# A change to a kernel

A Trainium2 kernel in raw Bass. Each change is traced through the code before it is run; then its result is given, and at the end why.

## The inputs

The reference program's inputs, by name, type and shape:

~~~text
x: float32 [16, 256, 256]
ctx_1024: float32 [16, 77, 256]
L0_attn_w_qkv: float32 [768, 256]
L0_attn_w_out: float32 [256, 256]
L0_attn_b_out: float32 [256]
L0_xattn_Wq: float32 [256, 256]
L0_xattn_bq: float32 [256]
L0_xattn_Wk: float32 [256, 256]
L0_xattn_bk: float32 [256]
L0_xattn_Wv: float32 [256, 256]
L0_xattn_bv: float32 [256]
L0_ffn_ln1_weight: float32 [256]
L0_ffn_ln1_bias: float32 [256]
L0_ffn_ln2_weight: float32 [256]
L0_ffn_ln2_bias: float32 [256]
L0_ffn_qkv_weight: float32 [384, 256]
L0_ffn_proj_weight: float32 [256, 256]
L0_ffn_router_weight: float32 [8, 256]
L0_ffn_moe_w1: float32 [8, 256, 512]
L0_ffn_moe_w2: float32 [8, 512, 256]
~~~

## The kernel

This version passes the check below. Parts that the changes do not touch are left out, as marked.

~~~python
from contextlib import ExitStack
import numpy as np
import concourse.bass as bass
from concourse import mybir
F32 = mybir.dt.float32
F32R = mybir.dt.float32r
BF16 = mybir.dt.bfloat16
I32 = mybir.dt.int32
U32 = mybir.dt.uint32
ALU = mybir.AluOpType
ACT = mybir.ActivationFunctionType
AX = mybir.AxisListType.X
P = 128
B, N, D = 16, 256, 256
TOKENS = B * N
C = D // P
T = N // P
HD = 16
CTX = 77
H, KV = 16, 4
REP = H // KV
# ... lines 22 to 27 left out
BLK = P // B
# ... lines 29 to 33 left out
LOW = -1e38
BIG = 3.4028234663852886e38
class Steps:
    def __init__(self, eng, sem):
        self.eng, self.sem, self.base, self.n = eng, sem, 0, 0
    def mark(self, ins):
        ins.then_inc(self.sem, 1)
        self.n += 1
        return self.base + self.n
    def need(self, value):
        self.eng.wait_ge(self.sem, value)
    def need_apart(self, value):
        wait_apart(self.eng, self.sem, value)
    def chain(self, ins):
        self.need(self.mark(ins))
    def repeat(self, count, per):
        entry = self.base + self.n
        with self.eng.Fori(0, count) as j:
            self.base, self.n = j * per + entry, 0
            yield j
            assert self.n == per, f"{self.n} steps a turn"
        self.base, self.n = entry + count * per, 0
def wait(eng, sem, value):
    if not isinstance(value, int) or value > 0:
        eng.wait_ge(sem, value)
def wait_apart(eng, sem, value):
    eng.wait_ge(sem, value)
    eng.nop(nofuse=True)
def bcast(ap, shape):
    return ap.to_broadcast(shape)
class Batch:
# ... lines 65 to 69 left out
    def there(self):
        return not isinstance(self.n, int) or 0 <= self.n < B
def upto(n):
    return min(n, B) if isinstance(n, int) else n
class Memory:
    def __init__(self, nc, stack, prefix):
        self.nc, self.stack, self.prefix = nc, stack, prefix
    def sb(self, name, shape, dt=F32):
        return self.stack.enter_context(self.nc.sbuf_tensor(f"{self.prefix}_{name}", shape, dt))
    def ps(self, name, shape):
        return self.stack.enter_context(self.nc.psum_tensor(f"{self.prefix}_{name}", shape, F32))
    def sem(self, name):
        return self.stack.enter_context(self.nc.semaphore(f"{self.prefix}_{name}"))
def split_products(nc, out, pairs, start=True, stop=True):
    for i, ((a_hi, a_lo), (b_hi, b_lo)) in enumerate(pairs):
        nc.tensor.matmul(out, a_hi, b_hi, start=(start and i == 0), stop=False)
        nc.tensor.matmul(out, a_hi, b_lo, start=False, stop=False)
        ins = nc.tensor.matmul(out, a_lo, b_hi, start=False, stop=(stop and i == len(pairs) - 1))
    return ins
def layer_norm_stats(steps, nc, rows, stats, mv, to_pool):
    k = rows.shape[1]
    for t in range(k):
        last = steps.mark(nc.vector.bn_stats(stats[:, t, :], rows[:, t, :]))
    steps.need_apart(last)
    for t in range(k):
        ins = nc.vector.bn_aggr(mv[:, t, :], stats[:, t, :])
        if t < k - 1:
            steps.mark(ins)
    ins.then_inc(to_pool, 1)
def context_keys(nc, mem_all, dram, const, kept):
# ... lines 100 to 159 stand in the diff
                        nc.scalar.activation(kept[name + "_hi"][:, cs, :], whole[name][:, cs, :], ACT.Copy)\
# ... lines 161 to 178 stand in the diff
                        nc.vector.tensor_tensor(kept[name + "_lo"][:, cs, :], whole[name][:, cs, :],
                                                kept[name + "_hi"][:, cs, :].bitcast(F32), ALU.subtract).then_inc(weights_split, 1)
                dve.wait_ge(weights_split, C + 1)
# ... lines 182 to 204 stand in the diff
def two_attentions(nc, mem_all, dram, const, kept, keep):
    with ExitStack() as stack:
        m = Memory(nc, stack, "at")
        w_qkv_hi, w_out_hi, b_out, w_v, b_v = (kept[n] for n in ("w_qkv_hi", "w_out_hi", "b_out", "w_v", "b_v"))
        w_qkv_lo, w_out_lo = kept["w_qkv_lo"], kept["w_out_lo"]
        qk, k_bias, weights_in = kept["qk"], kept["k_bias"], kept["weights_in"]
        resid, x2_out = keep["resid"], keep["x2_out"]
        x_t = kept["x_t"]
        x_hi = [m.sb(f"x_hi{i}", [P, C, N], F32R) for i in range(2)]
        x_lo = [m.sb(f"x_lo{i}", [P, C, N], F32R) for i in range(2)]
        x_tok = [m.sb(f"x_tok{i}", [P, T, D]) for i in range(2)]
        e_q, r_q = m.sb("e_q", [P, C * N]), m.sb("r_q", [P, C * N])
        e_k, r_k = m.sb("e_k", [P, T, D]), m.sb("r_k", [P, T, D])
        q = [m.sb(f"q{i}", [P, C, N]) for i in range(2)]
        k = [m.sb(f"k{i}", [P, T, D]) for i in range(2)]
        v = [m.sb(f"v{i}", [P, T, C, P + 1]) for i in range(2)]
        kv_sum = m.sb("kv_sum", [P, C, P + P // HD])
# ... lines 222 to 244 left out
        p_sum = p_x1 = m.ps("p_sum_x1", [P, C, N])
        p_q = p_s = m.ps("p_q_s", [P, C, N])
        p_kv = [m.ps(f"p_kv{t}", [P, 2 * D]) for t in range(T)]
        p_num = [m.ps("p_num_v", [P, 2 * D]), m.ps("p_num_p", [P, 2 * D])]
        p_v, p_p = p_num
        p_out = p_att = m.ps("p_out_att", [P, 2, D])
        p_o = m.ps("p_o", [P, T, D])
        x_t_in = kept["x_t_in"]
        x_tok_in, ctx_in = ([m.sem(f"{n}{i}") for i in range(2)] for n in ("x_tok_in", "ctx_in"))
        s_ready, var_ready, var_done, rstd_ready = (
            [m.sem(f"{n}{i}") for i in range(2)] for n in ("s_ready", "var_ready", "var_done", "rstd_ready"))
        (ones_set, q_mm, kv_mm, sum_mm, num_mm, out_mm, q_exp, kv_act, att_mm, q_ready, k_ready, diag_ready, att_ready, att_high, att_split, x_high,
         x_split,
         bias_added, x1_ready, x1_bv_ready, x1_t_mm, s_mm, p_t_mm, v_mm, o_mm, x1_t_ready, sc_ready, exp_done,
         prob_t_ready, xv_ready, x2_ready, mean_scaled, shift_ready, own_var_step, x2_scale_ready, dve_step) = (m.sem(n) for n in (
             "ones_set", "q_mm", "kv_mm", "sum_mm", "num_mm", "out_mm", "q_exp", "kv_act", "att_mm", "q_ready", "k_ready",
             "diag_ready", "att_ready", "att_high", "att_split", "x_high", "x_split", "bias_added", "x1_ready", "x1_bv_ready", "x1_t_mm", "s_mm", "p_t_mm", "v_mm",
             "o_mm", "x1_t_ready", "sc_ready", "exp_done", "prob_t_ready", "xv_ready", "x2_ready", "mean_scaled", "shift_ready", "own_var_step", "x2_scale_ready", "dve_step"))
        def pipeline(step, repeat):
            for b in range(-1, 4):
                step(Batch(b // 2, b % 2))
            for j in repeat(B // 2 - 3):
                step(Batch(j + 2, 0))
                step(Batch(j + 2, 1))
            for b in range(B - 2, B + 3):
# ... lines 270 to 275 left out
        with nc.Block() as block:
            @block.sync
            def _(sp):
                def load_x_t(k):
                    wait(sp, x_split, k.n - 1)
                    sp.dma_start(x_t[k.par][:, :, :], dram["x_t"][:, :, bass.ds(k.n * N, N)]).then_inc(x_t_in[k.par], 16)
                def load_later_weights():
                    for name in ("ln1_w", "ln1_b", "ln2_w", "ln2_b"):
                        sp.dma_start(keep[name][:, :], dram[name]).then_inc(keep["weights_in"], 16)
                    for name in ("w_qkv2", "w_router"):
                        sp.dma_start(keep[name][:, :, :], dram[name]).then_inc(keep["weights_in"], 16)
                    for half in range(2):
                        sp.dma_start(keep["w_proj"][half * P // 2:(half + 1) * P // 2, :, :], dram["w_proj"])\
                          .then_inc(keep["weights_in"], 16)
                def load_experts(k):
                    sp.dma_start(keep["w1"][:, k.n:k.n + 1, :], dram["moe_w1_rows"][:, k.n:k.n + 1, :])\
                      .then_inc(keep["experts_in"], 16)
                    sp.dma_start(keep["w2"][:, 2 * k.n:2 * k.n + 2, :], dram["moe_w2_rows"][:, 2 * k.n:2 * k.n + 2, :])\
                      .then_inc(keep["experts_in"], 16)
                def load_rows(k):
                    if k.off(2).there:
                        load_x_t(k.off(2))
                    wait(sp, s_ready[0], k.n - 1)
                    sp.dma_start(x_tok[k.par][:, :, :], dram["x_rows"][:, bass.ds(k.n * T, T), :])\
                      .then_inc(x_tok_in[k.par], 16)
                def load_context(k):
                    wait(sp, v_mm, k.n - 1)
                    sp.dma_start(ctx_b[k.par][:, :, :], dram["ctx_t"][:, :, bass.ds(k.n * CTX, CTX)])\
                      .then_inc(ctx_in[k.par], 16)
                    load_experts(k)
                def place_rows(k):
                    sp.wait_ge(x2_ready, k.n + 1)
                    sp.wait_ge(x2_scale_ready, k.n + 1)
                    for t in range(T):
                        sp.dma_start(resid[bass.ds(k.n * BLK + t * (BLK // T), BLK // T), :, :], x2[k.par][:, t, :])\
                          .then_inc(x2_out[k.par], 16)
                for n in range(2):
                    load_rows(Batch(0, n))
                    load_context(Batch(0, n))
                load_later_weights()
                for n in range(2, B + 4):
                    if n < B:
                        load_rows(Batch(n // 2, n % 2))
                    if n >= 4:
                        place_rows(Batch((n - 4) // 2, n % 2))
                    if n < B:
                        load_context(Batch(n // 2, n % 2))
            @block.gpsimd
            def _(pool):
# ... lines 325 to 328 left out
                def root(which, turns):
                    wait_apart(pool, var_ready[which], turns)
                    nc.gpsimd.tensor_scalar(var[which][:, :], mv[which][:, :, 1], EPS, None, ALU.add).then_inc(var_done[which], 1)
                    pool.wait_ge(var_done[which], turns)
                    nc.gpsimd.tensor_tensor(rstd[which][:, :], var[which][:, :], const["minus_half"][:, 0:T], ALU.pow)\
# ... lines 334 to 338 left out
                def step(k):
                    ahead, nxt, pre, old = k.off(2), k.off(1), k.off(-1), k.off(-2)
                    if pre.there:
# ... lines 342 to 344 left out
                        nc.gpsimd.tensor_tensor(x1_bv[pre.par][:, :, :], x1[pre.par][:, :, :],
                                                bcast(b_v[:, :].unsqueeze(1), [P, T, D]), ALU.add).then_inc(x1_bv_ready, 1)
                    if nxt.there:
                        pool.wait_ge(x_tok_in[nxt.par], nxt.turn * 16 + 16)
                        nc.gpsimd.tensor_tensor(x_tok[nxt.par][:, :, :], x_tok[nxt.par][:, :, :],
                                                bcast(b_out[:, :].unsqueeze(1), [P, T, D]), ALU.add).then_inc(bias_added, 1)
                    if ahead.there:
                        x_low(ahead)
                    if old.there:
                        root(1, old.n + 1)
                        pool.wait_ge(rstd_ready[1], old.n + 1)
                        nc.gpsimd.tensor_tensor(scaled_mean[:, :], mv[1][:, :, 0], rstd[1][:, :], ALU.mult).then_inc(mean_scaled, 1)
                        nc.gpsimd.tensor_tensor(own_var[:, :], mv[1][:, :, 1], rstd[1][:, :], ALU.mult).then_inc(own_var_step, 1)
                        wait_apart(pool, mean_scaled, old.n + 1)
                        nc.gpsimd.tensor_scalar(shift[:, :], scaled_mean[:, :], -1.0, None, ALU.mult).then_inc(shift_ready, 1)
                        done = old.n * 3
                        pool.wait_ge(own_var_step, done + 1)
                        nc.gpsimd.tensor_tensor(own_var[:, :], own_var[:, :], rstd[1][:, :], ALU.mult).then_inc(own_var_step, 1)
                        wait_apart(pool, own_var_step, done + 2)
                        nc.gpsimd.tensor_scalar(own_var[:, :], own_var[:, :], EPS, None, ALU.add).then_inc(own_var_step, 1)
                        pool.wait_ge(own_var_step, done + 3)
                        wait(pool, x2_out[old.par], old.turn * T * 16)
                        nc.gpsimd.tensor_tensor(x2[old.par][:, :, D], own_var[:, :], const["minus_half"][:, 0:T], ALU.pow)\
# ... lines 368 to 371 left out
            def _(act):
# ... lines 373 to 377 left out
                def kv_features(k, t):
# ... lines 379 to 384 left out
                    nc.scalar.activation(v[k.par][:, t, :, 0:P], p_kv[t][:, D:2 * D].rearrange("p (c e) -> p c e", c=C),
                                         ACT.Copy).then_inc(kv_act, 1)
                def high_x(k):
                    act.wait_ge(x_t_in[k.par], k.turn * 16 + 16)
                    wait(act, kv_mm, (k.n - 1) * T)
                    nc.scalar.activation(x_hi[k.par][:, :, :], x_t[k.par][:, :, :], ACT.Copy).then_inc(x_high, 1)
                def high_att(k):
                    act.wait_ge(att_mm, k.n + 1)
                    wait(act, out_mm, k.n)
                    nc.scalar.activation(att_hi[:, :, :], p_att[:, :, :], ACT.Copy).then_inc(att_high, 1)
                def x1_t_copy(k):
                    act.wait_ge(x1_t_mm, k.n + 1)
                    wait(act, s_mm, k.n)
                    nc.scalar.activation(x1_t[:, :, :], p_x1[:, :, :], ACT.Copy).then_inc(x1_t_ready, 1)
# ... lines 399 to 404 left out
                def prob_t_copy(k):
                    act.wait_ge(p_t_mm, k.n + 1)
                    wait(act, o_mm, k.n)
                    nc.scalar.activation(prob_t[:, :, :], p_p[0:CTX, 0:T * P].rearrange("p (t n) -> p t n", t=T),
                                         ACT.Copy).then_inc(prob_t_ready, 1)
                def xv_copy(k):
                    act.wait_ge(v_mm, k.n + 1)
                    nc.scalar.activation(xv[:, :], p_v[0:CTX, 0:D], ACT.Copy).then_inc(xv_ready, 1)
                def normalise_and_store(k):
                    wait(act, x2_out[k.par], k.turn * T * 16)
                    act.wait_ge(shift_ready, k.n + 1)
                    for t in range(T):
                        ins = nc.scalar.activation(x2[k.par][:, t, 0:D], s[1][:, t, :], ACT.Identity,
                                                   bias=shift[:, t:t + 1], scale=rstd[1][:, t:t + 1])
# ... lines 419 to 443 left out
            def _(dve):
                steps = Steps(dve, dve_step)
                def q_combine(k):
                    dve.wait_ge(q_exp, k.n + 1)
                    wait(dve, num_mm, k.n - 1)
                    nc.vector.scalar_tensor_tensor(q[k.par][:, :, :].rearrange("p c n -> p (c n)"), e_q[:, :], 1.0, r_q[:, :],
                                                   ALU.min, ALU.add).then_inc(q_ready, 1)
                def k_combine(n):
                    dve.wait_ge(kv_act, n.n * T + T)
                    wait(dve, sum_mm, n.n - 1)
                    nc.vector.scalar_tensor_tensor(k[n.par][:, :, :], e_k[:, :, :], 1.0, r_k[:, :, :],
                                                   ALU.min, ALU.add).then_inc(k_ready, 1)
# ... lines 456 to 464 left out
                        ins = nc.vector.tensor_scalar(kv_sum[:, c, P:], const["head_mask"][:, :], p_sum[:, c, P:P + 1],
                                                      None, ALU.mult)
# ... lines 467 to 521 left out
                def scores(n):
# ... lines 523 to 528 left out
                    nc.vector.tensor_scalar(top[:, :], top[:, :], -1.0, None, ALU.mult).then_inc(sc_ready, 1)
# ... lines 530 to 553 left out
            def _(pe):
                def project_q(n):
# ... lines 556 to 558 left out
                    for o in range(C):
                        cols = slice(o * P, (o + 1) * P)
# ... lines 561 to 629 left out
                        ins = nc.tensor.transpose(p_p[0:CTX, t * P:(t + 1) * P], prob[:, t, :], const["identity"][:, :])
# ... lines 631 to 675 left out
class Banks:
    def __init__(self, m, name, banks, order):
        self.banks = banks
        self.full = [m.sem(f"{name}_full{i}") for i in range(len(banks))]
        self.free = [m.sem(f"{name}_free{i}") for i in range(len(banks))]
# ... lines 681 to 685 left out
    def fill(self, pe, *what):
# ... lines 687 to 692 left out
    def read(self, eng, *what):
        self.wait_full(eng, *what)
        bank, _ = self.turn(*what)
        return self.banks[bank], self.free[bank]
    def wait_read(self, eng, *what):
        bank, turn = self.turn(*what)
        eng.wait_ge(self.free[bank], turn + 1)
class Region:
    def __init__(self, nc, start, kbytes):
        self.nc, self.start, self.end = nc, start, start + kbytes * 1024
    def place(self, name, kbyte, shape, dt=F32):
        offset = self.start + int(kbyte * 1024)
# ... lines 705 to 710 left out
class ExpertWeights:
    def __init__(self, nc, m, keep, w1_hi, w2_hi):
# ... lines 713 to 716 left out
        self.high_made = {n: m.sem(f"{n}_high") for n in ("w1", "w2")}
        self.split = {n: m.sem(f"{n}_split") for n in ("w1", "w2")}
    def make_high(self, name, e):
        rows = slice(e * self.per[name], (e + 1) * self.per[name])
        self.nc.scalar.activation(self.high[name][:, rows, :], self.keep[name][:, rows, :], ACT.Copy).then_inc(self.high_made[name], 1)
# ... lines 722 to 726 left out
def second_half(nc, dram, const, keep):
    with ExitStack() as stack:
# ... lines 729 to 737 left out
        with nc.Block() as block:
            @block.sync
            def _(sp):
                moe["sync"](sp)
            @block.gpsimd
            def _(pool):
                attention["gpsimd"](pool)
                moe["gpsimd"](pool)
            @block.scalar
            def _(act):
                attention["scalar"](act)
                moe["scalar"](act)
            @block.vector
            def _(dve):
                attention["vector"](dve)
                moe["vector"](dve)
            @block.tensor
            def _(pe):
                attention["tensor"](pe)
                moe["tensor"](pe)
# ... lines 758 to 763 left out
def batch_axis_attention(nc, m, dram, const, keep, weights, early):
    HALF = P // 2
    w_qkv, w_proj, w_router, ln1_w, ln1_b, ln2_w, ln2_b = (
        keep[n] for n in ("w_qkv2", "w_proj", "w_router", "ln1_w", "ln1_b", "ln2_w", "ln2_b"))
    prefix, ones, ident_b, hidden_keys, own_kv = (const[n] for n in ("prefix", "ones", "ident_b", "hidden_keys", "own_kv"))
# ... lines 769 to 813 left out
    s = {n: m.sem(n) for n in names}
    keep["keep_done"] = s["keep_done"]
    def gpsimd_program(pool):
        done = s["pool_const"]
        nc.gpsimd.iota(experts[:, :], [[1, E]], base=0, channel_multiplier=0,
                       allow_small_or_imprecise_dtypes=True).then_inc(done, 1)
        nc.gpsimd.iota(segments[:, :], [[SEGMENT, E]], base=0, channel_multiplier=0,
                       allow_small_or_imprecise_dtypes=True).then_inc(done, 1)
# ... lines 822 to 825 left out
        nc.gpsimd.iota(tail_no[:, :], [[0, 1]], base=2 * TOKENS, channel_multiplier=1,
                       allow_small_or_imprecise_dtypes=True).then_inc(done, 1)
        nc.gpsimd.iota(tile_no[:, :], [[1, MOE_TILES]], base=0, channel_multiplier=0,
                       allow_small_or_imprecise_dtypes=True).then_inc(done, 1)
        nc.gpsimd.iota(tokens[:, :], [[1, TILES]], base=0, channel_multiplier=TILES,
                       allow_small_or_imprecise_dtypes=True).then_inc(done, 1)
# ... lines 832 to 834 left out
        steps = Steps(pool, s["pool_step"])
        def root(g):
# ... lines 837 to 839 left out
            steps.chain(nc.gpsimd.tensor_tensor(rstd_h[:, :], var[:, :], const["minus_half"][:, :], ALU.pow))
            steps.chain(nc.gpsimd.tensor_tensor(mean[:, :], mv_h[:, :, 0], rstd_h[:, :], ALU.mult))
            nc.gpsimd.tensor_scalar(shift_h[:, :], mean[:, :], -1.0, None, ALU.mult).then_inc(s["h_rstd"], 1)
# ... lines 843 to 845 left out
        def residual(g):
            pool.wait_ge(s["h_ready"], 2 * g + 2)
            for i in range(2):
                rows = resid[:, g * NI + 2 * i:g * NI + 2 * i + 2, 0:D]
                nc.gpsimd.tensor_tensor(rows, rows, h_rows[:, 2 * i:2 * i + 2, :], ALU.add).then_inc(s["keep_done"], 1)
# ... lines 851 to 863 left out
    def scalar_program(act):
        act.wait_ge(keep["weights_in"], 128)
        act.wait_ge(keep["experts_in"], 32 * B)
        for e in early[:2]:
            weights.make_high("w1", e)
        for par in range(2):
            act.wait_ge(x2_out[par], B // 2 * T * 16)
# ... lines 871 to 878 left out
        def second_rows(g):
# ... lines 880 to 884 left out
            for u in range(NI):
                ins = nc.scalar.activation(xh2[g % SENDS][:, u, 0:D], h_rows[:, u, :], ACT.Identity,
                                           bias=shift_h[:, u:u + 1], scale=rstd_h[:, u:u + 1])
# ... lines 888 to 921 left out
        def values(g, j):
# ... lines 923 to 926 left out
            nc.scalar.activation(v_diag[g % 2][:, 4 * j:4 * j + 4, :], bank[:, :].rearrange("p (b n) -> p b n", n=P),
                                 ACT.Copy).then_inc(free, 1)
        def outputs(g, y):
# ... lines 930 to 933 left out
            nc.scalar.activation(o_t[:, :, y, :].rearrange("p r (t b) -> p b r t", b=BLK),
                                 bank[:, :].rearrange("p (b r t) -> p b r t", b=BLK, r=REP), ACT.Copy).then_inc(free, 1)
# ... lines 936 to 979 left out
    def vector_program(dve):
        steps = Steps(dve, s["dve_step"])
# ... lines 982 to 985 left out
        def keys(g):
# ... lines 987 to 991 left out
            for ip in range(2):
                src = bank[:, ip * P:(ip + 1) * P].rearrange("p (t b) -> p b t", b=BLK).unsqueeze(2)
# ... lines 994 to 998 left out
        def values(g):
# ... lines 1000 to 1003 left out
            for ip in range(2):
                src = bank[:, 256 + ip * P:256 + (ip + 1) * P].rearrange("p (t b) -> p b t", b=BLK).unsqueeze(2)
# ... lines 1006 to 1023 left out
        def normalise_prob(g, i):
# ... lines 1025 to 1027 left out
            nc.vector.tensor_tensor(prob[i][:, :, :], prob[i][:, :, :],
                                    bcast(rec[i][:, :].unsqueeze(2), [P, 32, B]), ALU.mult).then_inc(s["prob_ready"], 1)
        added = {}
        def add(g, i):
# ... lines 1032 to 1088 left out
        for par in range(2):
            dve.wait_ge(x2_out[par], B // 2 * T * 16)
# ... lines 1091 to 1120 left out
    def tensor_program(pe):
# ... lines 1122 to 1147 left out
        def scores(g):
# ... lines 1149 to 1154 left out
            for b2 in range(BLK // 2):
                for ip in range(2):
                    cols = slice((b2 * 2 + ip) * HALF, (b2 * 2 + ip + 1) * HALF)
# ... lines 1158 to 1256 left out
def experts(nc, m, dram, const, keep, weights):
    count, experts, segments, one_e, tile_no = (keep[n] for n in ("count", "experts", "segments", "one_e", "tile_no"))
    n_tiles, up_to, before = m.sb("n_tiles", [P, E]), m.sb("up_to", [P, E]), m.sb("before", [P, E])
# ... lines 1260 to 1286 left out
    s = {n: m.sem(n) for n in names}
    xm_in = [m.sem(f"xm_in{i}") for i in range(2)]
    ym_out = [m.sem(f"ym_out{i}") for i in range(2)]
# ... lines 1290 to 1300 left out
    var_ready, var_done, rstd_ready, shift_ready, out_ready, sum_mm, sum_read = (
        m.sem(n) for n in ("var_ready", "var_done", "rstd_ready", "shift_ready", "out_ready", "sum_mm", "sum_read"))
    SETS = len(keep["banks"]) // 2
    y_in = [m.sem(f"y_in{j}") for j in range(len(TURNS))]
    out_stored = m.sem("out_stored")
# ... lines 1306 to 1309 left out
    def end_sync(sp):
        for par in range(2):
            sp.wait_ge(ym_out[par], 16 * (LAST // 2 + 1 - par))
# ... lines 1313 to 1328 left out
                nc.tensor.matmul(sums(j, h), const["identity"][:, :], keep["resid"][:, pair_of(j, h), 0:D], start=True, stop=False)
# ... lines 1330 to 1334 left out
                ins = nc.tensor.matmul(sums(j, h), const["identity"][:, :], y_rows[:, 0, pair_of(j, h), :], start=False, stop=True)
# ... lines 1336 to 1347 left out
            nc.gpsimd.tensor_tensor(en_rstd[par][:, 0:wide], en_var[par][:, 0:wide], const["minus_half"][:, 0:wide], ALU.pow)\
              .then_inc(rstd_ready, 1)
    def end_vector(dve, steps):
        V = nc.vector
        def move_mean(j):
# ... lines 1353 to 1355 left out
            V.scalar_tensor_tensor(en_shift[par][:, 0:wide], en_mv[par][:, 0:wide, 0], -1.0, en_rstd[par][:, 0:wide],
                                   ALU.mult, ALU.mult).then_inc(shift_ready, 1)
# ... lines 1358 to 1374 left out
    def end_scalar(act):
        for j, (first, wide) in enumerate(TURNS):
            par = j % 2
            act.wait_ge(shift_ready, j + 1)
            for t in range(wide):
                ins = nc.scalar.activation(out_rows[:, first + t, :], y_rows[:, 0, first + t, :], ACT.Identity,
                                           bias=en_shift[par][:, t:t + 1], scale=en_rstd[par][:, t:t + 1])
# ... lines 1382 to 1404 left out
    def sync_program(sp):
        store_tails(sp, 0, E // 2)
        sp.wait_ge(s["tails_out"], 16 * E)
        for i in range(SENDS):
            sp.wait_ge(keep["scattered"][i], (GROUPS + SENDS - 1 - i) // SENDS * NI * 2 * 16)
        sp.wait_ge(s["table_ready"], 1)
        def load(t, par):
            row = sp.value_load(first_i[0:1, bass.ds(t, 1)], min_val=0, max_val=E * SEGMENT - P)
            wait(sp, s["x_mm"], t - 1)
            wait(sp, s["token_ready"], t - 1)
            sp.dma_start(xm[par][:, :], dram["dispatched"][bass.ds(row, P), :]).then_inc(xm_in[par], 16)
# ... lines 1416 to 1436 left out
    def scalar_program(act):
        store_tails(act, E // 2, E)
        act.wait_ge(keep["keep_done"], GROUPS * 2)
        def x_copy(t, par):
            act.wait_ge(s["x_mm"], t + 1)
            wait(act, s["x_split"], t - 1)
            for c in range(C):
                ins = nc.scalar.activation(xm_t[par][:, c, :], p_x[:, c, :], ACT.Identity,
                                           bias=keep["ln2_b"][:, c:c + 1], scale=keep["ln2_w"][:, c:c + 1])
# ... lines 1446 to 1450 left out
        def hid_high(t, par):
            wait(act, s["y_mm"], t - 1)
            for half, cs in enumerate(HALVES):
                act.wait_ge(s["t_mm"], 2 * t + half + 1)
                nc.scalar.activation(hid_hi[par][:, cs, :], p_t[half], ACT.Copy).then_inc(s["hid_high"], 1)
# ... lines 1456 to 1459 left out
        def step(turn, t, par, more=True):
# ... lines 1461 to 1469 left out
    def vector_program(dve):
        V = nc.vector
        steps = Steps(dve, s["dve_step"])
# ... lines 1473 to 1499 left out
        def gates_and_homes(t, par):
            dve.wait_ge(s["token_ready"], t + 1)
            steps.chain(V.tensor_tensor(hit[:, :], token[par][:, 1:3],
                                        bcast(expert_f[:, bass.ds(t, 1)], [P, 2]), ALU.is_equal))
            steps.mark(V.tensor_tensor(hit_gate[:, :], hit[:, :], token[par][:, 3:5], ALU.mult))
            steps.chain(V.scalar_tensor_tensor(home_f[par][:, :], hit[:, 1:2], float(TOKENS), token[par][:, 0:1],
                                               ALU.mult, ALU.add))
            V.tensor_tensor(gate[par][:, :], hit_gate[:, 0:1], hit_gate[:, 1:2], ALU.add)\
# ... lines 1508 to 1519 left out
        def split_hidden(t, par):
            wait(dve, s["y_mm"], t - 1)
            for half, cs in enumerate(HALVES):
# ... lines 1523 to 1525 left out
        def y_gated(turn, t, par):
            wait(dve, ym_out[par], turn * 16)
            dve.wait_ge(s["home_ready"], t + 1)
            steps.mark(V.tensor_copy(home[par][:, :], home_f[par][:, :]))
            dve.wait_ge(s["y_mm"], t + 1)
            V.tensor_scalar(ym[par], p_y[par][:, 0:D], gate[par][:, 0:1], None, ALU.mult)\
# ... lines 1532 to 1543 left out
        def step(turn, t, par, more=True):
# ... lines 1545 to 1557 left out
    def tensor_program(pe):
        def turn_x(turn, t, par):
            pe.wait_ge(xm_in[par], turn * 16 + 16)
            wait(pe, s["x_ready"], t)
            for c in range(C):
                ins = nc.tensor.transpose(p_x[:, c, :], xm[par][:, c * P:(c + 1) * P], const["identity"][:, :])
            ins.then_inc(s["x_mm"], 1)
        def pairs(hi, lo, w_hi, w_lo, per, expert):
            own_hi, own_lo = (w[:, bass.ds(expert * per, per), :] for w in (w_hi, w_lo))
            return [((hi[:, c, :], lo[:, c, :]), (own_hi[:, c, :], own_lo[:, c, :])) for c in range(per)]
        def up(t, par, expert):
            pe.wait_ge(s["x_split"], t + 1)
            wait(pe, s["hid_ready"], t - 1)
            split_products(nc, p_h[par][:, :], pairs(x_hi[par], x_lo[par], w1_hi, w1_lo, C, expert))\
                .then_inc(s["h_mm"], 1)
        def turn_hidden(t, par):
            pe.wait_ge(s["hid_ready"], t + 1)
            wait(pe, s["hid_split"], 2 * t)
            for half in range(2):
                for c in range(K4 // 2):
                    cols = slice((half * K4 // 2 + c) * P, (half * K4 // 2 + c + 1) * P)
                    ins = nc.tensor.transpose(p_t[half][:, c, :], hid[par][:, cols], const["identity"][:, :])
                ins.then_inc(s["t_mm"], 1)
        def down(t, par, expert):
            wait(pe, s["y_ready"], t - 1)
            parts = pairs(hid_hi[par], hid_lo[par], w2_hi, w2_lo, K4, expert)
            for half, cs in enumerate(HALVES):
# ... lines 1585 to 1603 left out
        def step(turn, t, par, more=True):
# ... lines 1605 to 1612 left out
            turn_hidden(t, par)
            down(t, par, expert_of(par))
        pe.wait_ge(s["table_ready"], 1)
        moe_pipeline(first, step, end, plain_repeat(pe))
        end_tensor(pe)
    return {"sync": sync_program, "gpsimd": gpsimd_program, "scalar": scalar_program, "vector": vector_program, "tensor": tensor_program}
def constants(nc, m, dram):
    const = {
        "identity": m.sb("identity", [P, P]),
        "head_mask": m.sb("head_mask", [P, 8]),
        "minus_half": m.sb("minus_half", [P, NI]),
        "prefix": m.sb("prefix", [P, P], BF16),
        "ones": m.sb("ones", [P, P], BF16),
        "ident_b": m.sb("ident_b", [P, P], BF16),
        "hidden_keys": m.sb("hidden_keys", [P, 512], BF16),
        "own_kv": m.sb("own_kv", [P, KV]),
    }
# ... lines 1630 to 1669 stand in the diff
        m = Memory(nc, stack, "all")
        def scratch(name, shape):
            return nc.dram_tensor(name, shape, F32, kind="Internal").ap()
        rows = "(t p) d -> p t d"
        dram = dict(dram)
        dram["x_rows"] = dram["x"].rearrange(rows, p=P)
        dram["moe_w1_rows"] = dram["moe_w1"].rearrange("p e c f -> p (e c) f")
        dram["moe_w2_rows"] = dram["moe_w2"].rearrange("p e k h -> p (e k) h")
        dram["dispatched"] = scratch("dispatched", [E * SEGMENT, ROW])
        dram["results"] = scratch("results", [2 * TOKENS + P, D])
        dram["results_of"] = [dram["results"][k * TOKENS:(k + 1) * TOKENS, :].rearrange("(p i) d -> p i d", p=P)
                              for k in range(2)]
        dram["out_group"] = dram["out"].rearrange("(p i) d -> p i d", p=P)
        const = constants(nc, m, dram)
        keep = {"resid": m.sb("resid", [P, TILES, D + 1]), "x2_out": [m.sem(f"x2_out{i}") for i in range(2)],
                "w1": m.sb("w1", [P, E * C, F]), "w2": m.sb("w2", [P, E * K4, D]), "experts_in": m.sem("experts_in"),
                "w_qkv2": m.sb("w_qkv2", [P, C, (REP + 2) * KV * HD]),
                "w_proj": m.sb("w_proj", [P, REP, D]), "w_router": m.sb("w_router", [P, C, E]), "weights_in": m.sem("weights_in")}
        keep |= {name: m.sb(name, [P, C]) for name in ("ln1_w", "ln1_b", "ln2_w", "ln2_b")}
        with ExitStack() as attention_stack:
            n = Memory(nc, attention_stack, "shared")
            kept = {"w_qkv_hi": n.sb("w_qkv_hi", [P, C, 3 * D], F32R), "w_qkv_lo": n.sb("w_qkv_lo", [P, C, 3 * D], F32R),
                    "w_out_hi": n.sb("w_out_hi", [P, C, D], F32R), "w_out_lo": n.sb("w_out_lo", [P, C, D], F32R),
                    "w_v": n.sb("w_v", [P, C, D]),
                    "x_t": [n.sb(f"x_t{i}", [P, C, N]) for i in range(2)], "x_t_in": [n.sem(f"x_t_in{i}") for i in range(2)],
                    "b_out": n.sb("b_out", [P, D]), "b_v": n.sb("b_v", [P, D]), "qk": n.sb("qk", [P, C, B * CTX]),
                    "k_bias": n.sb("k_bias", [P, B * CTX]), "weights_in": n.sem("weights_in")}
            context_keys(nc, m, dram, const, kept)
            two_attentions(nc, m, dram, const, kept, keep)
        keep |= {
# ... lines 1700 to 1707 left out
            "scattered": [m.sem(f"scattered{i}") for i in range(SENDS)],
        }
        second_half(nc, dram, const, keep)
def kernel(x, ctx_1024, L0_attn_w_qkv, L0_attn_w_out, L0_attn_b_out, L0_xattn_Wq, L0_xattn_bq, L0_xattn_Wk, L0_xattn_bk,
           L0_xattn_Wv, L0_xattn_bv, L0_ffn_ln1_weight, L0_ffn_ln1_bias, L0_ffn_ln2_weight, L0_ffn_ln2_bias,
           L0_ffn_qkv_weight, L0_ffn_proj_weight, L0_ffn_router_weight, L0_ffn_moe_w1, L0_ffn_moe_w2):
    from concourse import bacc
    from concourse.bass_utils import run_bass_kernel_spmd
    def dense(a):
        return np.ascontiguousarray(a)
    def features_first(a):
        return dense(np.asarray(a).T.reshape(C, P, -1).transpose(1, 0, 2))
    def columns(a):
        return dense(np.asarray(a).reshape(C, P).T)
    def heads_by_turn(rows):
        return rows.reshape(KV, REP, HD, D).transpose(1, 0, 2, 3).reshape(H * HD, D)
    x_rows = np.asarray(x).reshape(TOKENS, D)
    arrays = {
        "x": dense(x_rows),
        "x_t": features_first(x_rows),
        "w_qkv": features_first(L0_attn_w_qkv),
        "w_out": features_first(L0_attn_w_out),
# ... lines 1730 to 1736 stand in the diff
        "xb_v": dense(L0_xattn_bv),
        "w_qkv2": features_first(np.concatenate([heads_by_turn(np.asarray(L0_ffn_qkv_weight)[:H * HD]),
                                                 np.asarray(L0_ffn_qkv_weight)[H * HD:]])),
        "w_proj": dense(heads_by_turn(np.asarray(L0_ffn_proj_weight).T).reshape(REP, KV * HD, D).transpose(1, 0, 2)),
        "w_router": features_first(L0_ffn_router_weight),
        "moe_w1": dense(np.asarray(L0_ffn_moe_w1).reshape(E, C, P, F).transpose(2, 0, 1, 3)),
        "moe_w2": dense(np.asarray(L0_ffn_moe_w2).reshape(E, K4, P, D).transpose(2, 0, 1, 3)),
        "ln1_w": columns(L0_ffn_ln1_weight),
        "ln1_b": columns(L0_ffn_ln1_bias),
        "ln2_w": columns(L0_ffn_ln2_weight),
        "ln2_b": columns(L0_ffn_ln2_bias),
    }
    nc = bacc.Bacc("TRN2", target_bir_lowering=False, num_devices=1)
    dram = {
        name: nc.dram_tensor(f"in_{name}_dram", a.shape, mybir.dt.from_np(a.dtype), kind="ExternalInput").ap()
        for name, a in arrays.items()
    }
    dram["out"] = nc.dram_tensor("out_0_dram", (TOKENS, D), F32, kind="ExternalOutput").ap()
    decoder_kernel(nc, dram)
    r = run_bass_kernel_spmd(nc, [{f"in_{name}_dram": a for name, a in arrays.items()}], core_ids=[0])
    return r.results[0]["out_0_dram"].reshape(B, N, D)
~~~

## The check

Each version is built for the chip and then run in the instruction-level simulator with its race detector on. The run must end, and the outputs must be finite and agree with the reference within bounds. A version can fail by a data race, a semaphore race, a deadlock, NaN or inf, wrong values, a read of memory that it has not written, or a refusal by the build. The simulator fills memory that was never written with NaN and refuses most reads of bytes that still belong to an earlier tile. The race detector takes semaphore waits and drains, with what follows from them, as order. Queue order serves between TensorE's matmuls and transposes, except in the row-tile case below; on another engine it does not order a compute instruction's write after an earlier compute instruction's read, whatever the distance. It also counts as data races, when nothing orders them, two engines on one PSUM bank and 32-partition quadrant, reads included; two matmuls from different row tiles of one tiling mode into one bank and quadrant; and two Pool instructions in which different Q7 cores both read or both write the same 16 partitions, the cores being counted from each operand's start partition. A wait on an engine's compute instruction covers its earlier compute instructions. Most reads of SBUF or PSUM bytes last written under another tensor's name are refused, padding included.

## Change 1, to the kernel above

~~~diff
--- before.py
+++ after.py
@@ -100,60 +100,66 @@
     KEYS = B * CTX
     PIECES = 4
     CH = KEYS // PIECES
-    SPLIT_AFTER = PIECES * C + 4
+    SPLIT_AFTER = 4
     qk, k_bias = kept["qk"], kept["k_bias"]
     with ExitStack() as stack:
         m = Memory(nc, stack, "ck")
-        w_q, w_k = m.sb("w_q", [P, C, D]), m.sb("w_k", [P, C, D])
+        w_k = m.sb("w_k", [P, C, D])
+        w_q_bq = m.sb("w_q_bq", [P, C, D + P])
         whole = {name: m.sb(name, list(kept[name + "_hi"].shape)) for name in ("w_qkv", "w_out")}
         b_q, b_k = m.sb("b_q", [P, C]), m.sb("b_k", [P, C])
-        b_q_cols = m.sb("b_q_cols", [P, C, P])
+        mixed = m.sb("mixed", [P, C, D + P])
+        offset = m.sb("offset", [P, C + 1])
         ctx_t = m.sb("ctx_t", [P, C, KEYS])
-        k_t = m.sb("k_t", [P, C, KEYS])
+        p_mixed = [m.ps(f"p_mixed{c}", [P, 512]) for c in range(C)]
+        p_offset = m.ps("p_offset", [P, 512])
         p_set = [m.ps(f"p_set{i}", [P, 512]) for i in range(4)]
         wk_in, wq_in, biases_in = m.sem("wk_in"), m.sem("wq_in"), m.sem("biases_in")
         ctx_in = [m.sem(f"ctx_in{i}") for i in range(PIECES)]
-        bq_cols, piece_mm = m.sem("bq_cols"), m.sem("piece_mm")
+        bq_cols, mixed_mm, mixed_ready, piece_mm = m.sem("bq_cols"), m.sem("mixed_mm"), m.sem("mixed_ready"), m.sem("piece_mm")
         weights_high, weights_split = m.sem("weights_high"), m.sem("weights_split")
         act_read, dve_read = m.sem("act_read"), m.sem("dve_read")
         w_parts = {SPLIT_AFTER + 2 * c: ("w_qkv", slice(c, c + 1)) for c in range(C)} | {SPLIT_AFTER + 2 * C: ("w_out", slice(0, C))}
         part_in = [m.sem(f"part_in{i}") for i in range(C + 1)]
-        pieces = [("k", o, ch) for ch in range(PIECES) for o in range(C)]
-        for ch in range(PIECES):
-            pieces += [("qk", o, ch) for o in range(C)] + [("bias", 0, ch)]
+        pieces = [(o, ch) for ch in range(PIECES) for o in range(C + 1)]
+        def out_of(o, ch):
+            cols = slice(ch * CH, (ch + 1) * CH)
+            return qk[:, o, cols] if o < C else k_bias[:, cols]
+        def columns_of(o):
+            return slice(o * P, (o + 1) * P)
         def wait_read(eng, n):
             eng.wait_ge(dve_read if n % 2 else act_read, n // 2 + 1)
         with nc.Block() as block:
             @block.sync
             def _(sp):
                 sp.dma_start(w_k[:, :, :], dram["xw_k"]).then_inc(wk_in, 16)
+                sp.dma_start(w_q_bq[:, :, 0:D], dram["xw_q"]).then_inc(wq_in, 16)
                 for ch in range(PIECES):
                     cols = slice(ch * CH, (ch + 1) * CH)
                     sp.dma_start(ctx_t[:, :, cols], dram["ctx_t"][:, :, cols]).then_inc(ctx_in[ch], 16)
-                sp.dma_start(w_q[:, :, :], dram["xw_q"]).then_inc(wq_in, 16)
                 for c in range(C):
                     sp.dma_start(whole["w_qkv"][:, c, :], dram["w_qkv"][:, c, :]).then_inc(part_in[c], 16)
                 sp.dma_start(whole["w_out"][:, :, :], dram["w_out"]).then_inc(part_in[C], 16)
                 for i in range(2):
                     sp.dma_start(kept["x_t"][i][:, :, :], dram["x_t"][:, :, i * N:(i + 1) * N]).then_inc(kept["x_t_in"][i], 16)
                 sp.dma_start(kept["w_v"][:, :, :], dram["xw_v"]).then_inc(kept["weights_in"], 16)
+            @block.gpsimd
+            def _(pool):
+                const["on_gpsimd"](pool)
             @block.scalar
             def _(act):
+                act.dma_start(b_q[:, :], dram["xb_q"]).then_inc(biases_in, 16)
                 act.dma_start(b_k[:, :], dram["xb_k"]).then_inc(biases_in, 16)
-                act.dma_start(b_q[:, :], dram["xb_q"]).then_inc(biases_in, 16)
                 act.dma_start(kept["b_out"][:, :], dram["b_out"].partition_broadcast(P)).then_inc(kept["weights_in"], 16)
                 act.dma_start(kept["b_v"][:, :], dram["xb_v"].partition_broadcast(P)).then_inc(kept["weights_in"], 16)
-                act.wait_ge(biases_in, 32)
+                act.wait_ge(mixed_mm, 1)
+                nc.scalar.activation(mixed[:, 0, :], p_mixed[0][:, 0:D + P], ACT.Copy).then_inc(mixed_ready, 1)
+                act.wait_ge(mixed_ready, C + 1)
                 for n in range(0, len(pieces), 2):
-                    kind, o, ch = pieces[n]
-                    cols = slice(ch * CH, (ch + 1) * CH)
+                    o, ch = pieces[n]
                     act.wait_ge(piece_mm, n + 1)
-                    src = p_set[n % 4][:, 0:CH]
-                    if kind == "k":
-                        ins = nc.scalar.activation(k_t[:, o, cols], src, ACT.Identity, bias=b_k[:, o:o + 1])
-                    else:
-                        ins = nc.scalar.activation(qk[:, o, cols] if kind == "qk" else k_bias[:, cols], src, ACT.Copy)
-                    ins.then_inc(act_read, 1)
+                    nc.scalar.activation(out_of(o, ch), p_set[n % 4][:, 0:CH], ACT.Identity, bias=offset[:, o:o + 1])\
+                      .then_inc(act_read, 1)
                     if n in w_parts:
                         name, cs = w_parts[n]
                         act.wait_ge(part_in[(n - SPLIT_AFTER) // 2], 16)
@@ -161,18 +167,19 @@
                             .then_inc(weights_high, 1)
             @block.vector
             def _(dve):
+                const["on_vector"](dve)
                 dve.wait_ge(biases_in, 32)
-                nc.vector.tensor_copy(b_q_cols[:, :, :], bcast(b_q[:, :].unsqueeze(2), [P, C, P])).then_inc(bq_cols, 1)
+                nc.vector.tensor_copy(w_q_bq[:, :, D:], bcast(b_q[:, :].unsqueeze(2), [P, C, P])).then_inc(bq_cols, 1)
+                dve.wait_ge(mixed_mm, 2)
+                nc.vector.tensor_copy(mixed[:, 1, :], p_mixed[1][:, 0:D + P]).then_inc(mixed_ready, 1)
+                dve.wait_ge(mixed_mm, 3)
+                nc.vector.tensor_copy(offset[:, :], p_offset[:, 0:C + 1]).then_inc(mixed_ready, 1)
+                dve.wait_ge(mixed_ready, C + 1)
                 for n in range(1, len(pieces), 2):
-                    kind, o, ch = pieces[n]
-                    cols = slice(ch * CH, (ch + 1) * CH)
+                    o, ch = pieces[n]
                     dve.wait_ge(piece_mm, n + 1)
-                    src = p_set[n % 4][:, 0:CH]
-                    if kind == "k":
-                        ins = nc.vector.tensor_scalar(k_t[:, o, cols], src, b_k[:, o:o + 1], None, ALU.add)
-                    else:
-                        ins = nc.vector.tensor_copy(qk[:, o, cols] if kind == "qk" else k_bias[:, cols], src)
-                    ins.then_inc(dve_read, 1)
+                    nc.vector.tensor_scalar(out_of(o, ch), p_set[n % 4][:, 0:CH], offset[:, o:o + 1], None, ALU.add)\
+                      .then_inc(dve_read, 1)
                     if n - 1 in w_parts:
                         name, cs = w_parts[n - 1]
                         dve.wait_ge(weights_high, (n - 1 - SPLIT_AFTER) // 2 + 1)
@@ -182,23 +189,29 @@
             @block.tensor
             def _(pe):
                 pe.wait_ge(wk_in, 16)
-                for n, (kind, o, ch) in enumerate(pieces):
+                pe.wait_ge(wq_in, 16)
+                pe.wait_ge(bq_cols, 1)
+                for c in range(C):
+                    for f in range(C):
+                        ins = nc.tensor.matmul(p_mixed[c][:, 0:D + P], w_k[:, f, columns_of(c)], w_q_bq[:, f, :],
+                                               start=(f == 0), stop=(f == C - 1))
+                    ins.then_inc(mixed_mm, 1)
+                pe.wait_ge(biases_in, 32)
+                for o in range(C + 1):
+                    for f in range(C):
+                        ins = nc.tensor.matmul(p_offset[:, o:o + 1], w_q_bq[:, f, columns_of(o)], b_k[:, f:f + 1],
+                                               start=(f == 0), stop=(f == C - 1))
+                ins.then_inc(mixed_mm, 1)
+                pe.wait_ge(mixed_ready, C)
+                for n, (o, ch) in enumerate(pieces):
                     cols = slice(ch * CH, (ch + 1) * CH)
                     if n >= 4:
                         wait_read(pe, n - 4)
-                    if kind == "k":
+                    if o == 0:
                         pe.wait_ge(ctx_in[ch], 16)
-                        pairs = [(w_k[:, c, o * P:(o + 1) * P], ctx_t[:, c, cols]) for c in range(C)]
-                    else:
-                        if kind == "qk" and o == 0:
-                            pe.wait_ge(wq_in, 16)
-                            pe.wait_ge(bq_cols, 1)
-                            for c in range(C):
-                                wait_read(pe, ch * C + c)
-                        pairs = [(w_q[:, c, o * P:(o + 1) * P] if kind == "qk" else b_q_cols[:, c, :], k_t[:, c, cols])
-                                 for c in range(C)]
-                    for i, (lhs, rhs) in enumerate(pairs):
-                        ins = nc.tensor.matmul(p_set[n % 4][:, 0:CH], lhs, rhs, start=(i == 0), stop=(i == C - 1))
+                    for c in range(C):
+                        ins = nc.tensor.matmul(p_set[n % 4][:, 0:CH], mixed[:, c, columns_of(o)], ctx_t[:, c, cols],
+                                               start=(c == 0), stop=(c == C - 1))
                     ins.then_inc(piece_mm, 1)
                 wait_read(pe, len(pieces) - 1)
                 wait_read(pe, len(pieces) - 2)
@@ -1630,40 +1643,38 @@
     row_i, row_f, col_f, limit = m.sb("row_i", [P, 1], I32), m.sb("row_f", [P, 1]), m.sb("col_f", [P, B]), m.sb("limit", [P, B])
     identity, head_mask, prefix = const["identity"], const["head_mask"], const["prefix"]
     step, dve_step = m.sem("const_step"), m.sem("const_dve_step")
-    with nc.Block() as block:
-        @block.gpsimd
-        def _(pool):
-            nc.gpsimd.memset(identity[:, :], 0.0).then_inc(step, 1)
-            nc.gpsimd.memset(head_mask[:, :], 1.0).then_inc(step, 1)
-            nc.gpsimd.memset(const["minus_half"][:, :], -0.5).then_inc(step, 1)
-            nc.gpsimd.memset(prefix[:, :], 1.0).then_inc(step, 1)
-            nc.gpsimd.memset(const["ones"][:, :], 1.0).then_inc(step, 1)
-            nc.gpsimd.iota(row_i[:, :], [[0, 1]], base=0, channel_multiplier=1).then_inc(step, 1)
-            nc.gpsimd.iota(col_f[:, :], [[1, B]], base=0, channel_multiplier=0,
-                           allow_small_or_imprecise_dtypes=True).then_inc(step, 1)
-            pool.wait_ge(step, 7)
-            nc.gpsimd.affine_select(out=identity[:, :], in_=identity[:, :], compare_op=ALU.not_equal,
-                                    fill=1.0, base=0, pattern=[[-1, P]], channel_multiplier=1).then_inc(step, 1)
-            nc.gpsimd.affine_select(out=head_mask[:, :], in_=head_mask[:, :], compare_op=ALU.is_ge,
-                                    fill=0.0, base=0, pattern=[[-HD, 8]], channel_multiplier=1).then_inc(step, 1)
-            nc.gpsimd.affine_select(out=prefix[:, :], in_=prefix[:, :], compare_op=ALU.is_gt, fill=0.0, base=0,
-                                    pattern=[[1, P]], channel_multiplier=-1).then_inc(step, 1)
-            pool.wait_ge(step, 10)
-            nc.gpsimd.affine_select(out=head_mask[:, :], in_=head_mask[:, :], compare_op=ALU.is_ge,
-                                    fill=0.0, base=HD - 1, pattern=[[HD, 8]], channel_multiplier=-1).then_inc(step, 1)
-            pool.wait_ge(step, 11)
-        @block.vector
-        def _(dve):
-            steps = Steps(dve, dve_step)
-            dve.wait_ge(step, 11)
-            steps.chain(nc.vector.tensor_scalar(row_i[:, :], row_i[:, :], B - 1, None, ALU.bitwise_and))
-            steps.chain(nc.vector.tensor_copy(row_f[:, :], row_i[:, :]))
-            steps.chain(nc.vector.tensor_scalar(limit[:, :], col_f[:, :], row_f[:, 0:1], None, ALU.is_le))
-            steps.chain(nc.vector.tensor_scalar(limit[:, :], limit[:, :], -1.0, -LOW, ALU.add, ALU.mult))
-            steps.mark(nc.vector.tensor_copy(const["hidden_keys"][:, :].rearrange("p (n t) -> p n t", t=B),
-                                             bcast(limit[:, :].unsqueeze(1), [P, 32, B])))
-            steps.mark(nc.vector.tensor_copy(const["ident_b"][:, :], identity[:, :]))
-            steps.chain(nc.vector.tensor_tensor(const["own_kv"][:, :], head_mask[:, 0:KV], head_mask[:, KV:2 * KV], ALU.add))
+    def on_gpsimd(pool):
+        nc.gpsimd.memset(identity[:, :], 0.0).then_inc(step, 1)
+        nc.gpsimd.memset(head_mask[:, :], 1.0).then_inc(step, 1)
+        nc.gpsimd.memset(const["minus_half"][:, :], -0.5).then_inc(step, 1)
+        nc.gpsimd.memset(prefix[:, :], 1.0).then_inc(step, 1)
+        nc.gpsimd.memset(const["ones"][:, :], 1.0).then_inc(step, 1)
+        nc.gpsimd.iota(row_i[:, :], [[0, 1]], base=0, channel_multiplier=1).then_inc(step, 1)
+        nc.gpsimd.iota(col_f[:, :], [[1, B]], base=0, channel_multiplier=0,
+                       allow_small_or_imprecise_dtypes=True).then_inc(step, 1)
+        pool.wait_ge(step, 7)
+        nc.gpsimd.affine_select(out=identity[:, :], in_=identity[:, :], compare_op=ALU.not_equal,
+                                fill=1.0, base=0, pattern=[[-1, P]], channel_multiplier=1).then_inc(step, 1)
+        nc.gpsimd.affine_select(out=head_mask[:, :], in_=head_mask[:, :], compare_op=ALU.is_ge,
+                                fill=0.0, base=0, pattern=[[-HD, 8]], channel_multiplier=1).then_inc(step, 1)
+        nc.gpsimd.affine_select(out=prefix[:, :], in_=prefix[:, :], compare_op=ALU.is_gt, fill=0.0, base=0,
+                                pattern=[[1, P]], channel_multiplier=-1).then_inc(step, 1)
+        pool.wait_ge(step, 10)
+        nc.gpsimd.affine_select(out=head_mask[:, :], in_=head_mask[:, :], compare_op=ALU.is_ge,
+                                fill=0.0, base=HD - 1, pattern=[[HD, 8]], channel_multiplier=-1).then_inc(step, 1)
+        pool.wait_ge(step, 11)
+    def on_vector(dve):
+        steps = Steps(dve, dve_step)
+        dve.wait_ge(step, 11)
+        steps.chain(nc.vector.tensor_scalar(row_i[:, :], row_i[:, :], B - 1, None, ALU.bitwise_and))
+        steps.chain(nc.vector.tensor_copy(row_f[:, :], row_i[:, :]))
+        steps.chain(nc.vector.tensor_scalar(limit[:, :], col_f[:, :], row_f[:, 0:1], None, ALU.is_le))
+        steps.chain(nc.vector.tensor_scalar(limit[:, :], limit[:, :], -1.0, -LOW, ALU.add, ALU.mult))
+        steps.mark(nc.vector.tensor_copy(const["hidden_keys"][:, :].rearrange("p (n t) -> p n t", t=B),
+                                         bcast(limit[:, :].unsqueeze(1), [P, 32, B])))
+        steps.mark(nc.vector.tensor_copy(const["ident_b"][:, :], identity[:, :]))
+        steps.chain(nc.vector.tensor_tensor(const["own_kv"][:, :], head_mask[:, 0:KV], head_mask[:, KV:2 * KV], ALU.add))
+    const |= {"on_gpsimd": on_gpsimd, "on_vector": on_vector}
     return const
 def decoder_kernel(nc, dram):
     with ExitStack() as stack:
@@ -1730,7 +1741,7 @@
         "b_out": dense(L0_attn_b_out),
         "ctx_t": features_first(np.asarray(ctx_1024).reshape(-1, D)),
         "xw_q": dense(np.asarray(L0_xattn_Wq).reshape(C, P, D).transpose(1, 0, 2)),
-        "xw_k": features_first(L0_xattn_Wk),
+        "xw_k": dense(np.asarray(L0_xattn_Wk).reshape(C, P, D).transpose(1, 0, 2)),
         "xw_v": features_first(L0_xattn_Wv),
         "xb_q": columns(L0_xattn_bq),
         "xb_k": columns(L0_xattn_bk),
~~~

### Trace

1. The hunks in diff order.
 - `SPLIT_AFTER` becomes 4. SBUF loses `w_q`, `b_q_cols` and `k_t`, and gains `w_q_bq`, `mixed` and `offset`. PSUM gains `p_mixed0`, `p_mixed1` and `p_offset`.
 - Semaphores `mixed_mm` and `mixed_ready` are new, and `pieces` becomes `(o, ch)` pairs.
 - Sync loads `xw_q` into `w_q_bq[:, :, 0:D]` ahead of the context. GpSimd runs `on_gpsimd`.
 - Scalar loses its `biases_in` wait, copies `mixed[:, 0, :]`, then evacuates even pieces with an `offset` bias.
 - Vector runs `on_vector`, fills `w_q_bq[:, :, D:]`, copies `mixed[:, 1, :]` and `offset`, then evacuates odd pieces.
 - TensorE makes the mixed products and offsets, then multiplies `mixed` by `ctx_t`.
 - `constants` loses its block and returns two functions. The host layout of `xw_k` changes.

2. Algebra. The new `xw_k` gives `w_k[p, f, d] = Wk[f*128+p, d]`, the same layout as `xw_q`. The mixed matmul contracts the feature f, with columns c of `w_k` stationary, so `mixed[d, c, n]` is the sum over f of Wk[f, c*128+d] times Wq[f, n], or times bq[f] for n from 256 to 383. A piece then contracts the context dimension: o = 0, 1 give `qk`, and o = 2 uses columns 256:384 and gives the bias in all 128 rows. The offset is the sum of `w_q_bq[f, n]` times `b_k[f]`, which is the term from bk. The values agree up to rounding.

3. Shapes and space. The mixed output is 384 fp32, or 1536 bytes, inside one 2 KiB bank. A piece has CH = 1232/4 = 308 columns. Banks number 2 + 1 + 4 = 7 of 8. SBUF shrinks: 2048 + 1024 + 9856 bytes go and 3072 + 3072 + 12 come. Each access fits its tensor.

4. Does a second offset group in `p_offset` damage the first? Each `start` clears the bank's written bits but not its data, as the Trainium skill's PSUM page states. Column 0 is finished before column 1 starts, and nothing accumulates on it afterwards. All three columns survive.

5. Piece numbering. There are 12 pieces. Scalar takes n = 0, 2, ..., 10 and Vector takes 1, 3, ..., 11. `w_parts` has keys 4, 6 and 8, all even and below 12. Scalar waits on `part_in` 0, 1, 2; Vector at n = 5, 7, 9 waits for `weights_high` 1, 2, 3. Three splits result and the visible wait for `C + 1` = 3 is met.

6. Reuse of `p_set`. At n = 4 TensorE waits for piece 0, `act_read` 1; at n = 5 for piece 1, `dve_read` 1; at n = 11 for piece 7, `dve_read` 4. The tail waits for pieces 11 and 10, value 6 of each. The slots are ordered, and two engines never hold one bank.

7. Constants. `on_gpsimd` raises `step` to 7, 10 and 11 with its own waits; `on_vector` first waits for 11. Does Vector stall anyone for ever? GpSimd waits only on its own semaphore, so Vector proceeds to `bq_cols`, on which TensorE waits. The printed lines of `context_keys` use no constant otherwise, and the last chained Vector wait covers its earlier marks. This change closes without a cycle.

8. First operands on TensorE. It waits for `wk_in`, `wq_in` and `bq_cols`, which cover `w_k` and both halves of `w_q_bq`. The `biases_in` wait of 32 precedes use of `b_k`; 32 is the full total of the two DMAs, so their order is immaterial. Each piece's context is covered by the `ctx_in[ch]` wait at o = 0.

9. Evacuation of the mixed products. TensorE raises `mixed_mm` to 1 after `p_mixed[0]`, to 2 after `p_mixed[1]` and to 3 after the offsets. Scalar waits for 1 and reads bank 0; Vector waits for 2 and then 3. The three outputs lie in separate banks, so TensorE's later writes do not collide with the reads.

10. Who raises `mixed_ready`? Scalar adds 1 after `mixed[:, 0, :]`. Vector adds 1 after `mixed[:, 1, :]` and 1 after `offset[:, :]`. The total is 3. Scalar and Vector both wait for `C + 1` = 3, which needs all three, so their reads of `offset` are covered.

11. TensorE has `pe.wait_ge(mixed_ready, C)`, that is 2. Can 2 be reached without Scalar? Vector's offset copy waits only for `mixed_mm` 3, and TensorE issues those offset matmuls before its `mixed_ready` wait. Nothing makes Vector wait for Scalar's copy before the second increment. So Vector's two increments alone bring the value to 2, just as Scalar's one and Vector's first do.

12. What follows the wait? Piece 0 reads `mixed[:, 0, 0:128]` as its first stationary operand. If Vector supplied both increments, Scalar's write of those bytes may still be in flight. Do earlier waits close this? `wk_in`, `wq_in`, `bq_cols` and `biases_in` come from DMAs or Vector and say nothing of Scalar's copy. The next wait on Scalar is at n = 4 through `act_read`, after four pieces have read `mixed`. It remains open.

13. Does timing help? Scalar's copy can start one mixed product earlier than Vector's, so the usual schedule may give right numbers. The engines run independent streams, as the Trainium skill's architecture overview says, so that head start is no ordering. The wait is ambiguous whatever the timing.

14. Weighing. Indices, algebra, banks and constants hold. The fault is a wait for 2 on a semaphore with three increments from two engines, which different pairs can satisfy. The ambiguity belongs to the wait itself, which stands before the unordered read of `mixed[:, 0, :]` that would count as a data race. The forecast is a semaphore race at `mixed_ready`, with the data race on `mixed` the next likeliest report.

Verdict before the run: it fails with a semaphore race (chance of passing: 6 in 100).

### Result

The version failed with a semaphore race.

~~~text
SemaphoreRace: DVE (I-129) increments semaphore 118:ck_mixed_ready from 2 to 3 and is not ordered after PE (I-167)'s wait for it >= 2, which can be met by Activation (I-89) (incremented it to 1) and also by this update: on hardware the wait may pass after either.
~~~

## Trying a fix

Step 11 found this fault. The message's PE (I-167) is the wait for 2 on `mixed_ready`; Activation (I-89) raised it to 1, and DVE (I-129), by its count the `offset` copy, raises it to 3. The repair needs every copy counted: `C + 1`.

~~~diff
--- before.py
+++ after.py
@@ -203,5 +203,5 @@
                                                start=(f == 0), stop=(f == C - 1))
                 ins.then_inc(mixed_mm, 1)
-                pe.wait_ge(mixed_ready, C)
+                pe.wait_ge(mixed_ready, C + 1)
                 for n, (o, ch) in enumerate(pieces):
                     cols = slice(ch * CH, (ch + 1) * CH)
~~~

Three increments exist in all, so a wait for 3 needs Scalar's copy and both of Vector's, and no increment is left uncounted. The reads of both halves of `mixed` are then ordered. No cycle arises, because TensorE issues the offset matmuls and raises `mixed_mm` to 3 before this wait. The remaining risk is a second fault hidden by the first, perhaps where the constants now run; the traced waits and counts make that unlikely. Chance of passing: 93 in 100.

The patched version passed the check.

The pass confirms that a wait for all three increments clears the race and, in the simulator, that no second fault was hidden; it was not run on a chip. The patch cures the fault. It gives up one overlap: piece 0 now also waits for the `offset` copy, which no matmul reads. So the repair did not strictly need that copy counted: a semaphore of its own for the `offset` copy, awaited by Scalar and Vector, would leave `mixed_ready` two increments, and the wait for `C` would then need both halves of `mixed`; that form was not run. The printed lines show no other place to mend: the other waits on `mixed_ready` already ask for `C + 1`.

## Why change 1 failed

For a wait for at least a count, with increments of 1 each and, as here, none of them covered by the waiter's earlier waits, an increment that it did not count is safe only if ordered after the wait or after the increments that it counted; so the tools' source settles it. The `offset` copy follows Vector's first increment but not Scalar's.

Before the change, `wait_read` took each key piece from its own engine's `act_read` or `dve_read`, so one engine's increments could not stand in for the other's.

A chip is exposed too: the Trainium skill's architecture overview says engines run in parallel and synchronize only through semaphores, so a late Scalar copy would leave TensorE reading unfinished bytes. How often that happens was not measured.

The trace in hindsight. The trace's forecast was right. Steps 10 and 11 decided it, step 12 followed the consequence to piece 0's read, and step 13 rightly refused to take Scalar's head start as order.

The message settles the doubt at `mixed_ready`. The patched version passed with the algebra, layouts, `p_offset` groups and moved constants unchanged, which settles those for the simulator only. The data race on `mixed` that step 14 ranked second was not reported for the patched version, where the wait for `C + 1` orders Scalar's write before piece 0.

To carry over. When a change lets two engines increment one semaphore, list every increment that can arrive before each wait; with increments of 1 each, none of them covered by the waiter's earlier waits, a wait for fewer than the total is safe only if each increment it leaves out is ordered after the wait or after the ones it counts.
